# A change to a kernel

A Trainium2 kernel in Tile for eight cores. Each change is traced through the code before it is run; then its result is given, and at the end why.

## The kernel

This version passes the check below.

~~~python
from concourse import mybir
F32 = mybir.dt.float32
BF16 = mybir.dt.bfloat16
FP16 = mybir.dt.float16
U32 = mybir.dt.uint32
ALU = mybir.AluOpType
ACT = mybir.ActivationFunctionType
AX = mybir.AxisListType
ALL = [list(range(8))]
CORES = ("core_a", "core_b", "hbm")
EPS = 1e-5
def input_shard_spec():
    return {
        "L0_attn_states": (CORES, None, None),
        "L0_ffn_ln_g": (CORES, None),
        "L0_ffn_ln_b": (CORES, None),
        "L0_ffn_w1": (CORES, None, None),
        "L0_ffn_b1": (CORES, None),
        "L0_ffn_w2": (CORES, None, None),
    }
def kernel(tc, ins, outs):
    nc = tc.nc
    out = outs[0]
    V, S, G, T = nc.vector, nc.scalar, nc.gpsimd, nc.tensor
    with tc.sbuf_pool(name="const", bufs=1) as cp, \
         tc.sbuf_pool(name="work", bufs=2) as wp, \
         tc.psum_pool(name="bk", bufs=1) as bkp, \
         tc.manual_schedule():
        def bank(shape, dtype, name, tag):
            return bkp.tile(shape, dtype, name=name, tag=tag)
        x_sb = cp.tile([128, 2, 128], BF16, name="x_sb")
        nc.sync.dma_start(out=x_sb[:], in_=ins["L0_attn_states"][0].rearrange("(t p) d -> p t d", p=128))
        wqkv = [cp.tile([128, 1024], BF16, name="w" + n) for n in "qkv"]
        nc.scalar.dma_start(out=wqkv[0][:], in_=ins["L0_attn_Wq"][:, :])
        nc.sync.dma_start(out=wqkv[1][:], in_=ins["L0_attn_Wk"][:, :])
        nc.scalar.dma_start(out=wqkv[2][:], in_=ins["L0_attn_Wv"][:, :])
        w1n = cp.tile([128, 4, 128], BF16, name="w1n")
        nc.sync.dma_start(out=w1n[:], in_=ins["L0_ffn_w1"][0].rearrange("(p b) d -> p b d", b=4))
        gb = cp.tile([128, 128], BF16, name="gb")
        nc.sync.dma_start(out=gb[:], in_=ins["L0_ffn_ln_g"][0:1, :].to_broadcast([128, 128]))
        lb = cp.tile([128, 128], BF16, name="lb")
        nc.sync.dma_start(out=lb[:], in_=ins["L0_ffn_ln_b"][0:1, :].to_broadcast([128, 128]))
        w2n = cp.tile([128, 512], BF16, name="w2n")
        nc.sync.dma_start(out=w2n[:], in_=ins["L0_ffn_w2"][0])
        b1n = cp.tile([128, 4], BF16, name="b1n")
        nc.sync.dma_start(out=b1n[:], in_=ins["L0_ffn_b1"][0].rearrange("(p b) -> p b", b=4))
        cen = cp.tile([8, 128], BF16, name="cen")
        nc.sync.dma_start(out=cen[:], in_=ins["L0_ffn_centroids"][:, :])
        wo = cp.tile([128, 4, 2, 128], BF16, name="wo")
        nc.sync.dma_start(out=wo[:], in_=ins["L0_attn_Wo"].rearrange("(g i j) d -> i g j d", i=128, j=2))
        bo = cp.tile([1, 128], BF16, name="bo")
        nc.sync.dma_start(out=bo[:], in_=ins["L0_attn_bo"][:].unsqueeze(0))
        b2n = cp.tile([8, 128], BF16, name="b2n")
        nc.sync.dma_start(out=b2n[:], in_=ins["L0_ffn_b2"][:, :])
        brow = cp.tile([128, 128], BF16, name="brow")
        bvr = cp.tile([128, 512], BF16, name="bvr")
        def load_bias(g):
            nc.gpsimd.dma_start(out=brow[32 * g:32 * g + 4, :],
                                in_=ins["L0_attn_b" + "qk"[g // 2]][(g % 2) * 512:(g % 2) * 512 + 512].rearrange("(b p) -> b p", p=128))
        load_bias(0)
        load_bias(1)
        warm = cp.tile([128, 512], BF16, name="warm")
        V.memset(warm[:], 0.0)
        identf = cp.tile([128, 128], F32, name="identf")
        V.memset(identf[:], 0.0)
        selg = cp.tile([128, 4, 4], F32, name="selg")
        V.memset(selg[:], 0.0)
        G.affine_select(out=identf[:], in_=identf[:], compare_op=ALU.not_equal, fill=1.0, base=0,
                        pattern=[[-1, 128]], channel_multiplier=1)
        G.affine_select(out=selg[:], in_=selg[:], compare_op=ALU.not_equal, fill=1.0, base=0,
                        pattern=[[-32, 4], [-1, 4]], channel_multiplier=1)
        load_bias(2)
        load_bias(3)
        for g in range(2):
            nc.gpsimd.dma_start(out=bvr[32 * g:32 * g + 1, :], in_=ins["L0_attn_bv"][g * 512:(g + 1) * 512].unsqueeze(0))
        iota8 = cp.tile([128, 8], F32, name="iota8")
        G.iota(iota8[:], pattern=[[1, 8]], base=0, channel_multiplier=0, allow_small_or_imprecise_dtypes=True)
        tiny = cp.tile([128, 1], F32, name="tiny")
        V.memset(tiny[:], 0.0)
        S.activation(out=tiny[:], in_=tiny[:], func=ACT.Tanh)
        ones = cp.tile([128, 128], BF16, name="ones")
        V.memset(ones[:], 1.0)
        nhalf = cp.tile([128, 2], F32, name="nhalf")
        V.memset(nhalf[:], -0.5)
        vv = cp.tile([128, 2, 16, 66], FP16, name="vv")
        V.memset(vv[:, :, :, 64:66], 1.0)
        cmask = cp.tile([128, 2, 128], FP16, name="cmask")
        V.memset(cmask[:], 1.0)
        G.affine_select(out=cmask[:], in_=cmask[:], compare_op=ALU.is_ge, fill=0.0, base=0,
                        pattern=[[0, 2], [1, 128]], channel_multiplier=-1)
        identb = cp.tile([128, 128], BF16, name="identb")
        V.tensor_copy(identb[:], identf[:])
        sel4 = cp.tile([128, 4], F32, name="sel4")
        V.reduce_sum(sel4[:], selg[:].rearrange("p g b -> p b g"), axis=AX.X)
        sel = cp.tile([128, 4, 128], BF16, name="sel")
        V.tensor_copy(sel[:], sel4[:].unsqueeze(2).to_broadcast([128, 4, 128]))
        identh = cp.tile([128, 128], FP16, name="identh")
        def dummy(dst, n, cols=512):
            for _ in range(n):
                T.matmul(dst[:, 0:cols], lhsT=warm[:, 0:128], rhs=warm[:, 0:cols], start=True, stop=True)
        pw = bank([128, 512], F32, "pw", "ye")
        dummy(pw, 6)
        xT = cp.tile([128, 256], BF16, name="xT")
        for t in range(2):
            pst = bank([128, 128], BF16, "pst", ("av", "pt")[t])
            T.transpose(pst[:], x_sb[:, t, :], identb[:])
            V.tensor_copy(xT[:, t * 128:(t + 1) * 128], pst[:])
        V.tensor_copy(identh[:], identf[:])
        qT = cp.tile([128, 8, 256], FP16, name="qT")
        kT = cp.tile([128, 8, 256], FP16, name="kT")
        def tsl(t):
            return slice(t * 128, (t + 1) * 128)
        def proj_qk(t, i, tag):
            ps = bkp.tile([128, 8, 128], F32, name="ps", tag=tag)
            for h in range(2):
                g = i * 2 + h
                T.matmul(ps[:, h * 4:h * 4 + 4, :], lhsT=brow[32 * g:32 * g + 4, :], rhs=sel[32 * g:32 * g + 4, :, :],
                         start=True, stop=False)
            for b in range(8):
                T.matmul(ps[:, b, :], lhsT=wqkv[i][:, b * 128:(b + 1) * 128], rhs=xT[:, tsl(t)],
                         start=False, stop=(b % 4 == 3))
            S.activation(out=(qT, kT)[i][:, :, tsl(t)], in_=ps[:], func=ACT.Tanh)
        def proj_v(t, tag):
            ps = bkp.tile([128, 1024], F32, name="ps", tag=tag)
            for h in range(2):
                T.matmul(ps[:, h * 512:(h + 1) * 512], lhsT=ones[32 * h:32 * h + 1, :], rhs=bvr[32 * h:32 * h + 1, :], start=True, stop=False)
            for h in range(2):
                T.matmul(ps[:, h * 512:(h + 1) * 512], lhsT=xT[:, tsl(t)], rhs=wqkv[2][:, h * 512:(h + 1) * 512], start=False, stop=True)
            S.activation(out=vv[:, t, :, 0:64], in_=ps[:].rearrange("p (h d) -> p h d", d=64), func=ACT.Tanh)
        cT = cp.tile([128, 8], F32, name="cT")
        def prep_centroids():
            cs = cp.tile([8, 1], F32, name="cs")
            V.reduce_sum(cs[:], cen[:], axis=AX.X)
            V.tensor_scalar(out=cs[:], in0=cs[:], scalar1=1.0 / 128, scalar2=None, op0=ALU.mult)
            cc_ = cp.tile([8, 128], F32, name="cc_")
            V.tensor_scalar(out=cc_[:], in0=cen[:], scalar1=cs[:], scalar2=None, op0=ALU.subtract)
            return cc_
        def prep_centroids_T(cc_):
            pc = bank([128, 8], F32, "pc", "pt")
            T.transpose(pc[:], cc_[:], identf[0:8, 0:8])
            V.tensor_copy(cT[:], pc[:])
        mine = cp.tile([128, 1024], BF16, name="mine")
        wall = cp.tile([128, 8, 1024], BF16, name="wall")
        w1d = cp.tile([128, 4, 128], BF16, name="w1d")
        def expert_arith():
            gs = cp.tile([128, 128], F32, name="gs")
            V.tensor_scalar(out=gs[:], in0=gb[:], scalar1=(1.0 + EPS) ** -0.5, scalar2=None, op0=ALU.mult)
            tb = cp.tile([128, 4, 128], F32, name="tb")
            G.tensor_tensor(out=tb[:], in0=w1n[:], in1=lb[:].unsqueeze(1).to_broadcast([128, 4, 128]), op=ALU.mult)
            tg = cp.tile([128, 4, 128], F32, name="tg")
            V.tensor_tensor(out=tg[:], in0=w1n[:], in1=gs[:].unsqueeze(1).to_broadcast([128, 4, 128]), op=ALU.mult)
            V.tensor_tensor(out=w1d[:], in0=tg[:], in1=tg[:, :, 0:1].to_broadcast([128, 4, 128]), op=ALU.subtract)
            bsum = cp.tile([128, 4], F32, name="bsum")
            V.reduce_sum(bsum[:], tb[:], axis=AX.X)
            V.tensor_tensor(out=w1d[:, :, 0], in0=bsum[:], in1=b1n[:], op=ALU.add)
        def expert_T(src, o, tag):
            pt = bank([128, 512], BF16, "ptw", tag)
            for b in range(4):
                T.transpose(pt[:, b * 128:(b + 1) * 128], src[:, b, :], identb[:])
            V.tensor_copy(mine[:, o:o + 512], pt[:])
        def expert_send():
            with tc.collective(replica_groups=ALL, shared_outs=[wall[:]], sems=1) as cc:
                (recv,) = cc.sems
                inc = cc.remote_dma_broadcast_einops(wall[:], mine[:], remote_sem=recv, repeat="R p f -> S p R f")
                cc.wait_inc(recv, inc, acquire=[wall[:]])
        P, ctx, ctxT, PP = {}, {}, {}, {}
        for t in range(2):
            P[t] = cp.tile([128, 16, t + 1, 128], FP16, name=f"P{t}")
            ctx[t] = cp.tile([128, 16, 64], FP16, name=f"ctx{t}")
            ctxT[t] = cp.tile([128, 8, 128], FP16, name=f"ctxT{t}")
        rcall = cp.tile([128, 32], F32, name="rcall")
        def scores(t, c, tag):
            nk = t + 1
            ng = 8 // nk
            ps = bkp.tile([128, 2, ng // 2, nk, 128], F32, name="ps", tag=tag)
            for j in range(ng):
                h = c * ng + j
                pr = slice((h % 2) * 64, (h % 2) * 64 + 64)
                for k in range(nk):
                    T.matmul(ps[:, h % 2, j // 2, k, :], lhsT=kT[pr, h // 2, tsl(k)], rhs=qT[pr, h // 2, tsl(t)],
                             start=True, stop=True)
            return ps
        def exp(t, c, ps, lo, hi):
            ng = 8 // (t + 1)
            S.activation(out=P[t][:, c * ng + lo:c * ng + hi, :, :].rearrange("p (a b) k q -> p b a (k q)", b=2),
                         in_=ps[:, :, lo // 2:hi // 2].rearrange("p b a k q -> p b a (k q)"), func=ACT.Exp, scale=0.125)
        def mask4(t, g):
            dg = P[t][:, g * 4:g * 4 + 4, t, :]
            G.affine_select(out=dg, in_=dg, compare_op=ALU.is_ge, fill=0.0, base=0,
                            pattern=[[0, 4], [1, 128]], channel_multiplier=-1)
        def mask2(t, p):
            dg = P[t][:, p * 2:p * 2 + 2, t, :]
            V.tensor_tensor(out=dg, in0=dg, in1=cmask[:], op=ALU.mult)
        def av(t, h0, n):
            a = bank([128, n, 66], F32, "av", "av")
            for j in range(n):
                for k in range(t + 1):
                    T.matmul(a[:, j, 0:65], lhsT=P[t][:, h0 + j, k, :], rhs=vv[:, k, h0 + j, 0:65], start=(k == 0), stop=(k == t))
            return a
        def av_norm(t, h0, n, a):
            rc = rcall[:, t * 16 + h0:t * 16 + h0 + n]
            V.reciprocal(rc, a[:, :, 64])
            V.tensor_tensor(out=ctx[t][:, h0:h0 + n, :], in0=a[:, :, 0:64],
                            in1=rc.unsqueeze(2).to_broadcast([128, n, 64]), op=ALU.mult)
        def ctx_T(t, g):
            cv = ctx[t][:, g * 4:g * 4 + 4, :].rearrange("p h d -> p (h d)").rearrange("p (i j) -> p j i", j=2)
            pt = bank([128, 2, 128], FP16, "pt", "pt")
            for j in range(2):
                T.transpose(pt[:, j, :], cv[:, j, :], identh[:])
            V.tensor_copy(ctxT[t][:, g * 2:g * 2 + 2, :], pt[:])
        zt = {}
        def out_mm(t, po, g):
            if g == 0:
                T.matmul(po[:], lhsT=ones[0:1, :], rhs=bo[0:1, :], start=True, stop=False)
            for p in (g * 2, g * 2 + 1):
                T.matmul(po[:], lhsT=ctxT[t][:, p, :], rhs=wo[:, g, p % 2, :], start=False, stop=(p == 7))
        def out_z(t, po):
            zt[t] = z = wp.tile([128, 2, 128], F32, name="z", tag="z")
            S.activation(out=z[:, 0, :], in_=po[:], func=ACT.Tanh)
        def out_mmT(t, po):
            T.matmul(po[:], lhsT=bo[0:1, :], rhs=ones[0:1, :], start=True, stop=False)
            for p in range(8):
                T.matmul(po[:], lhsT=wo[:, p // 2, p % 2, :], rhs=ctxT[t][:, p, :], start=False, stop=(p == 7))
        def out_zT(t, po):
            z = zt[t]
            S.activation(out=z[:, 1, :], in_=po[:], func=ACT.Tanh)
            G.tensor_tensor(out=z[:, 1, :], in0=z[:, 1, :], in1=xT[:, tsl(t)], op=ALU.add)
        F = [dict() for _ in range(2)]
        final = [cp.tile([128, 128], BF16, name=f"final{t}") for t in range(2)]
        def stats(t):
            f = F[t]
            z = zt[t]
            V.tensor_tensor(out=z[:, 0, :], in0=z[:, 0, :], in1=x_sb[:, t, :], op=ALU.add)
            st = wp.tile([128, 6], F32, name="st", tag="st")
            V.bn_stats(st[:], z[:, 0, :])
            mv = f["mv"] = wp.tile([128, 2], F32, name="mv", tag="mv")
            V.bn_aggr(mv[:], st[:])
            r = f["r"] = wp.tile([128, 2], F32, name="r", tag="r")
            ve = wp.tile([128, 2], F32, name="ve", tag="ve")
            V.tensor_scalar(out=ve[:, 1:2], in0=mv[:, 1:2], scalar1=EPS * EPS / (1.0 + EPS), scalar2=None, op0=ALU.add)
            G.tensor_tensor(out=r[:, 1:2], in0=ve[:, 1:2], in1=nhalf[:, 1:2], op=ALU.pow)
            V.tensor_scalar(out=ve[:, 0:1], in0=mv[:, 1:2], scalar1=EPS, scalar2=None, op0=ALU.add)
            G.tensor_tensor(out=r[:, 0:1], in0=ve[:, 0:1], in1=nhalf[:, 0:1], op=ALU.pow)
            xh = f["xh"] = wp.tile([128, 128], FP16, name="xh", tag="xh")
            V.memset(xh[:, 0:1], 1.0)
        def xhat(t):
            f = F[t]
            V.tensor_scalar(out=f["xh"][:, 1:128], in0=zt[t][:, 0, 1:128], scalar1=f["mv"][:, 0:1], scalar2=f["r"][:, 1:2],
                            op0=ALU.subtract, op1=ALU.mult)
        def xhat_T(t):
            f = F[t]
            px = bank([128, 128], FP16, "px", "pt")
            T.transpose(px[:], f["xh"][:], identh[:])
            xhT = f["xhT"] = wp.tile([128, 128], FP16, name="xhT", tag="xhT")
            V.tensor_copy(xhT[:], px[:])
        def affinity(t):
            f = F[t]
            pa = bank([128, 8], F32, "pa", "pt")
            T.matmul(pa[:], lhsT=zt[t][:, 1, :], rhs=cT[:], start=True, stop=True)
            aff = wp.tile([128, 8], F32, name="aff", tag="aff")
            V.tensor_copy(aff[:], pa[:])
            mx = f["mx"] = wp.tile([128, 8], F32, name="mx", tag="mx")
            V.max(mx[:], aff[:])
            ix = wp.tile([128, 8], U32, name="ix", tag="ix")
            V.max_index(ix[:], mx[:], aff[:])
            mask = f["mask"] = wp.tile([128, 8], F32, name="mask", tag="mask")
            V.tensor_scalar(out=mask[:], in0=iota8[:], scalar1=ix[:, 0:1], scalar2=None, op0=ALU.is_equal)
        def alpha(t):
            f = F[t]
            r, mv = f["r"], f["mv"]
            al = f["al"] = wp.tile([128, 1], F32, name="al", tag="al")
            V.tensor_tensor(out=al[:], in0=f["mx"][:, 0:1], in1=r[:, 0:1], op=ALU.mult)
            S.activation(out=al[:], in_=al[:], func=ACT.Tanh, scale=0.5)
            V.tensor_scalar(out=al[:], in0=al[:], scalar1=0.5, scalar2=0.5, op0=ALU.mult, op1=ALU.add)
            am = f["am"] = wp.tile([128, 8], F32, name="am", tag="am")
            V.tensor_scalar(out=am[:], in0=f["mask"][:], scalar1=al[:], scalar2=None, op0=ALU.mult)
        def skip(t):
            f = F[t]
            r2 = wp.tile([128, 1], F32, name="r2", tag="r2")
            G.tensor_scalar(out=r2[:], in0=f["r"][:, 0:1], scalar1=2.0, scalar2=None, op0=ALU.mult)
            f["x2"] = x2 = wp.tile([128, 128], F32, name="x2", tag="x2")
            G.tensor_scalar(out=x2[:], in0=zt[t][:, 0, :], scalar1=f["mv"][:, 0:1], scalar2=r2[:], op0=ALU.subtract, op1=ALU.mult)
        def xmask(t, es, eng):
            f = F[t]
            xe = f.setdefault("xe", None) or wp.tile([128, 8, 128], FP16, name="xe", tag="xe", bufs=1)
            f["xe"] = xe
            for e in es:
                if eng is S:
                    S.activation(out=xe[:, e, :], in_=f["xh"][:], func=ACT.Copy, scale=f["mask"][:, e:e + 1])
                else:
                    eng.tensor_scalar(out=xe[:, e, :], in0=f["xh"][:], scalar1=f["mask"][:, e:e + 1], scalar2=None, op0=ALU.mult)
        def xmask_T(t, c):
            f = F[t]
            xm = f.setdefault("xm", None) or wp.tile([128, 8, 128], FP16, name="xm", tag="xm", bufs=1)
            f["xm"] = xm
            pt = bank([128, 4, 128], FP16, "ptx", "pt")
            for j in range(4):
                T.transpose(pt[:, j, :], f["xe"][:, c * 4 + j, :], identh[:])
            V.tensor_copy(xm[:, c * 4:c * 4 + 4, :], pt[:])
        def residual(t):
            f = F[t]
            pm = bank([8, 128], F32, "pm", "pt")
            T.transpose(pm[:], f["am"][:], identf[:])
            mT = wp.tile([8, 128], BF16, name="mT", tag="mT")
            V.tensor_copy(mT[:], pm[:])
            pb = bank([128, 128], F32, "pb", "pt")
            T.matmul(pb[:], lhsT=mT[:], rhs=b2n[:], start=True, stop=True)
            acc = f["acc"] = wp.tile([128, 128], F32, name="acc", tag="acc")
            V.tensor_tensor(out=acc[:], in0=pb[:], in1=f["x2"][:], op=ALU.add)
        def up(t, e, ph, eng):
            src = F[t]["xm"][:, e, :] if "xm" in F[t] else F[t]["xhT"][:]
            for j in range(4):
                T.matmul(ph[:, j, :], lhsT=wall[:, e, j * 128:(j + 1) * 128], rhs=src, start=True, stop=True)
            hh = wp.tile([128, 4, 128], BF16, name="hh", tag="hh", bufs=4)
            F[t][e] = hh
            if eng is None:
                S.activation(out=hh[:, 0:2], in_=ph[:, 0:2], func=ACT.Relu)
                V.tensor_scalar(out=hh[:, 2:4], in0=ph[:, 2:4], scalar1=0.0, scalar2=None, op0=ALU.max)
            elif eng is S:
                S.activation(out=hh[:], in_=ph, func=ACT.Relu)
            else:
                V.tensor_scalar(out=hh[:], in0=ph, scalar1=0.0, scalar2=None, op0=ALU.max)
        def down(t, e, py, first=True, last=True):
            hh = F[t][e]
            for j in range(4):
                T.matmul(py, lhsT=hh[:, j, :], rhs=wall[:, e, 512 + j * 128:512 + (j + 1) * 128],
                         start=(first and j == 0), stop=(last and j == 3))
            F[t]["y", e] = py
        def accum(t, e, sc=None):
            f = F[t]
            sc = f["am"][:, e:e + 1] if sc is None else sc
            V.scalar_tensor_tensor(out=f["acc"][:], in0=f["y", e], scalar=sc, in1=f["acc"][:], op0=ALU.mult, op1=ALU.add)
        def finish(t):
            f = F[t]
            st = wp.tile([128, 6], F32, name="st2", tag="st2")
            V.bn_stats(st[:], f["acc"][:])
            mv = wp.tile([128, 2], F32, name="mv2", tag="mv2")
            V.bn_aggr(mv[:], st[:])
            r3 = wp.tile([128, 1], F32, name="r3", tag="r3")
            V.tensor_scalar(out=mv[:, 1:2], in0=mv[:, 1:2], scalar1=EPS, scalar2=None, op0=ALU.add)
            G.tensor_tensor(out=r3[:], in0=mv[:, 1:2], in1=nhalf[:, 0:1], op=ALU.pow)
            V.tensor_scalar(out=final[t][:], in0=f["acc"][:], scalar1=mv[:, 0:1], scalar2=r3[:], op0=ALU.subtract, op1=ALU.mult)
        every = [cp.tile([128, 8, 128], BF16, name=f"every{t}") for t in range(2)]
        def gather(t):
            with tc.collective(replica_groups=ALL, shared_outs=[every[t][:]], sems=1) as cc:
                (recv,) = cc.sems
                inc = cc.remote_dma_broadcast_einops(every[t][:], final[t][:], remote_sem=recv, repeat="R p f -> S p R f")
                cc.wait_inc(recv, inc, acquire=[every[t][:]])
            nc.sync.dma_start(out=out[:, t * 128:(t + 1) * 128, :].rearrange("r p d -> p r d"), in_=every[t][:])
        proj_qk(0, 0, "A")
        proj_qk(0, 1, "B")
        expert_arith()
        proj_v(0, "A")
        expert_T(w2n[:].rearrange("p (f b) -> p b f", b=4), 512, "ph")
        pw = bank([128, 512], F32, "pw", "ye")
        cc_ = prep_centroids()
        dummy(pw, 2)
        sc = scores(0, 0, "B")
        exp(0, 0, sc, 0, 8)
        mask4(0, 0)
        mask4(0, 1)
        dummy(pw, 3)
        sc = scores(0, 1, "A")
        exp(0, 1, sc, 0, 8)
        mask4(0, 2)
        mask4(0, 3)
        expert_T(w1d[:], 0, "ph")
        expert_send()
        dummy(pw, 2)
        proj_qk(1, 0, "B")
        prep_centroids_T(cc_)
        a = av(0, 0, 4)
        av_norm(0, 0, 4, a)
        proj_qk(1, 1, "A")
        ctx_T(0, 0)
        a = av(0, 4, 4)
        av_norm(0, 4, 4, a)
        proj_v(1, "B")
        ctx_T(0, 1)
        a = av(0, 8, 4)
        av_norm(0, 8, 4, a)
        sc = scores(1, 0, "A")
        exp(1, 0, sc, 0, 4)
        mask4(1, 0)
        ctx_T(0, 2)
        a = av(0, 12, 4)
        av_norm(0, 12, 4, a)
        po0 = bank([128, 128], F32, "po0", "ye")
        for g in range(3):
            out_mm(0, po0, g)
        sc = scores(1, 1, "B")
        exp(1, 1, sc, 0, 4)
        mask4(1, 1)
        ctx_T(0, 3)
        a = av(1, 0, 4)
        av_norm(1, 0, 4, a)
        out_mm(0, po0, 3)
        out_z(0, po0)
        stats(0)
        sc = scores(1, 2, "A")
        po0T = bank([128, 128], F32, "po0T", "ph")
        out_mmT(0, po0T)
        exp(1, 2, sc, 0, 4)
        out_zT(0, po0T)
        ctx_T(1, 0)
        a = av(1, 4, 4)
        av_norm(1, 4, 4, a)
        sc = scores(1, 3, "B")
        exp(1, 3, sc, 0, 2)
        exp(1, 3, sc, 2, 4)
        mask4(1, 2)
        xhat(0)
        affinity(0)
        ctx_T(1, 1)
        po1 = bank([128, 128], F32, "po1", "ye")
        out_mm(1, po1, 0)
        a = av(1, 8, 4)
        av_norm(1, 8, 4, a)
        xmask(0, range(0, 4), V)
        out_mm(1, po1, 1)
        ctx_T(1, 2)
        mask2(1, 6)
        mask2(1, 7)
        a = av(1, 12, 4)
        av_norm(1, 12, 4, a)
        xmask_T(0, 0)
        out_mm(1, po1, 2)
        ctx_T(1, 3)
        xmask(0, range(4, 8), V)
        phA = bkp.tile([128, 2, 4, 128], F32, name="phA", tag="A")
        py0 = bank([128, 128], F32, "py0", "av")[:]
        out_mm(1, po1, 3)
        up(0, 0, phA[:, 0], S)
        out_z(1, po1)
        po1T = bank([128, 128], F32, "po1T", "ph")
        out_mmT(1, po1T)
        out_zT(1, po1T)
        xmask_T(0, 1)
        stats(1)
        alpha(0)
        up(0, 1, phA[:, 1], S)
        down(0, 0, py0, True, False)
        skip(0)
        up(0, 2, phA[:, 0], S)
        down(0, 1, py0, False, False)
        xhat(1)
        up(0, 3, phA[:, 1], S)
        xhat_T(1)
        affinity(1)
        down(0, 2, py0, False, False)
        up(0, 4, phA[:, 0], S)
        residual(0)
        down(0, 3, py0, False, False)
        phB = bkp.tile([128, 2, 4, 128], F32, name="phB", tag="B")
        def ph2(e):
            return (phB[:, 0], phB[:, 1], phA[:, 0], phA[:, 1])[e % 4]
        def y1(e):
            return bank([128, 128], F32, "y1", ("ye", "pt", "ph", "av")[e % 4])[:]
        up(0, 5, phB[:, 0], S)
        down(0, 4, py0, False, False)
        up(0, 6, phB[:, 1], S)
        down(0, 5, py0, False, False)
        up(0, 7, phA[:, 1], S)
        down(0, 6, py0, False, False)
        alpha(1)
        skip(1)
        up(1, 0, ph2(0), S)
        down(0, 7, py0, False, True)
        up(1, 1, ph2(1), V)
        residual(1)
        accum(0, 7, F[0]["al"][:])
        finish(0)
        up(1, 2, ph2(2), S)
        down(1, 0, y1(0))
        accum(1, 0)
        up(1, 3, ph2(3), S)
        down(1, 1, y1(1))
        accum(1, 1)
        gather(0)
        for e in range(2, 6):
            up(1, e + 2, ph2(e + 2), None if e == 5 else S)
            down(1, e, y1(e))
            accum(1, e)
        for e in range(6, 8):
            down(1, e, y1(e))
            accum(1, e)
        finish(1)
        gather(1)
~~~

## The check

Each version is built for the chip and then run in the instruction-level simulator with its race detector on. The run must end, and the outputs must be finite and agree with the reference within bounds. A version can fail by a data race, a semaphore race, a deadlock, NaN or inf, wrong values, a read of memory that it has not written, or a refusal by the build. The simulator fills memory that was never written with NaN and refuses most reads of bytes that still belong to an earlier tile. Tile gives a tile its slot at its first write; tiles of one tag take their slots in the order in which the code first writes them, while other ready work may be reordered; a deadlock over slots is found when the kernel is built. The race detector takes semaphore waits and drains, with what follows from them, as order. Queue order serves between TensorE's matmuls and transposes, except in the row-tile case below; on another engine it does not order a compute instruction's write after an earlier compute instruction's read, whatever the distance. It also counts as data races, when nothing orders them, two engines on one PSUM bank and 32-partition quadrant, reads included; two matmuls from different row tiles of one tiling mode into one bank and quadrant; and two Pool instructions in which different Q7 cores both read or both write the same 16 partitions, the cores being counted from each operand's start partition. A wait on an engine's compute instruction covers its earlier compute instructions. Most reads of SBUF or PSUM bytes last written under another tensor's name are refused, padding included.

## Change 1, to the kernel above

~~~diff
--- before.py
+++ after.py
@@ -28,10 +28,16 @@
          tc.manual_schedule():
         def bank(shape, dtype, name, tag):
             return bkp.tile(shape, dtype, name=name, tag=tag)
+        brow = cp.tile([128, 128], BF16, name="brow")
+        bvr = cp.tile([128, 512], BF16, name="bvr")
+        def load_bias(eng, g):
+            eng.dma_start(out=brow[32 * g:32 * g + 4, :],
+                                in_=ins["L0_attn_b" + "qk"[g // 2]][(g % 2) * 512:(g % 2) * 512 + 512].rearrange("(b p) -> b p", p=128))
         x_sb = cp.tile([128, 2, 128], BF16, name="x_sb")
         nc.sync.dma_start(out=x_sb[:], in_=ins["L0_attn_states"][0].rearrange("(t p) d -> p t d", p=128))
         wqkv = [cp.tile([128, 1024], BF16, name="w" + n) for n in "qkv"]
         nc.scalar.dma_start(out=wqkv[0][:], in_=ins["L0_attn_Wq"][:, :])
+        load_bias(nc.sync, 1)
         nc.sync.dma_start(out=wqkv[1][:], in_=ins["L0_attn_Wk"][:, :])
         nc.scalar.dma_start(out=wqkv[2][:], in_=ins["L0_attn_Wv"][:, :])
         w1n = cp.tile([128, 4, 128], BF16, name="w1n")
@@ -52,13 +58,9 @@
         nc.sync.dma_start(out=bo[:], in_=ins["L0_attn_bo"][:].unsqueeze(0))
         b2n = cp.tile([8, 128], BF16, name="b2n")
         nc.sync.dma_start(out=b2n[:], in_=ins["L0_ffn_b2"][:, :])
-        brow = cp.tile([128, 128], BF16, name="brow")
-        bvr = cp.tile([128, 512], BF16, name="bvr")
-        def load_bias(g):
-            nc.gpsimd.dma_start(out=brow[32 * g:32 * g + 4, :],
-                                in_=ins["L0_attn_b" + "qk"[g // 2]][(g % 2) * 512:(g % 2) * 512 + 512].rearrange("(b p) -> b p", p=128))
-        load_bias(0)
-        load_bias(1)
+        load_bias(nc.gpsimd, 0)
+        load_bias(nc.gpsimd, 2)
+        load_bias(nc.gpsimd, 3)
         warm = cp.tile([128, 512], BF16, name="warm")
         V.memset(warm[:], 0.0)
         identf = cp.tile([128, 128], F32, name="identf")
@@ -69,8 +71,6 @@
                         pattern=[[-1, 128]], channel_multiplier=1)
         G.affine_select(out=selg[:], in_=selg[:], compare_op=ALU.not_equal, fill=1.0, base=0,
                         pattern=[[-32, 4], [-1, 4]], channel_multiplier=1)
-        load_bias(2)
-        load_bias(3)
         for g in range(2):
             nc.gpsimd.dma_start(out=bvr[32 * g:32 * g + 1, :], in_=ins["L0_attn_bv"][g * 512:(g + 1) * 512].unsqueeze(0))
         iota8 = cp.tile([128, 8], F32, name="iota8")
@@ -103,6 +103,8 @@
         xT = cp.tile([128, 256], BF16, name="xT")
         for t in range(2):
             pst = bank([128, 128], BF16, "pst", ("av", "pt")[t])
+            if t == 1:
+                dummy(pw, 1)
             T.transpose(pst[:], x_sb[:, t, :], identb[:])
             V.tensor_copy(xT[:, t * 128:(t + 1) * 128], pst[:])
         V.tensor_copy(identh[:], identf[:])
@@ -350,9 +352,10 @@
         proj_qk(0, 0, "A")
         proj_qk(0, 1, "B")
         expert_arith()
+        pw = bank([128, 512], F32, "pw", "ye")
+        dummy(pw, 2)
         proj_v(0, "A")
         expert_T(w2n[:].rearrange("p (f b) -> p b f", b=4), 512, "ph")
-        pw = bank([128, 512], F32, "pw", "ye")
         cc_ = prep_centroids()
         dummy(pw, 2)
         sc = scores(0, 0, "B")
~~~

### Trace

1. The hunks, in the diff's order.
   - Hunk 1: `brow` and `bvr` are created ahead of `x_sb`, `load_bias` takes an engine, and `load_bias(nc.sync, 1)` stands between the `wq` and `wk` loads. It touches `brow` rows 32 to 35.
   - Hunk 2: the old definitions and calls for groups 0 and 1 go. `load_bias(nc.gpsimd, 0)`, `2` and `3` come before the `warm` memset.
   - Hunk 3: the late calls for groups 2 and 3, which stood after the two `affine_select`s, go.
   - Hunk 4: `dummy(pw, 1)` is issued before the second x transpose. It touches tag "ye"; the transpose uses tag "pt".
   - Hunk 5: the second `pw` tile of tag "ye" is created before `proj_v(0, "A")`, with two extra dummies.

2. Who writes `brow` before its first read? Group 0 is loaded by gpsimd into rows 0–3, group 1 by sync into rows 32–35, group 2 by gpsimd into rows 64–67 and group 3 by gpsimd into rows 96–99. Each occurs exactly once. The reader is `lhsT=brow[32 * g:32 * g + 4, :]` with g = i*2+h: `proj_qk(0, 0)` reads groups 0 and 1, and `proj_qk(0, 1)` reads groups 2 and 3. Every row that is read is loaded under the name `brow`, and every load precedes its read in code order. Rows 4–31 and their like stay unwritten, and no matmul names them.

3. Are the indices right? Group 1 takes `"qk"[0]`, so bq, elements 512 to 1023, arranged as 4 rows of 128. Group 2 takes bk 0 to 511 and group 3 takes bk 512 to 1023. These are the slices of the old function; only the issuing engine is a parameter. `proj_qk` at i=0, h=1 reads rows 32–35 for blocks 4–7, which matches.

4. Is the transfer legal on sync? The Trainium skill's DMA page ties casting and accumulation during a DMA to the gpsimd path, so a bias of another dtype would be refused on sync. The dtype of `L0_attn_bq` is not printed. `L0_attn_bo`, `L0_ffn_b1` and `L0_ffn_b2` already go through sync into BF16 tiles, as do all weights, so a BF16 bq follows the same pattern. The destination steps partitions in dim 0 only, four rows of 256 contiguous bytes, and the outer dim of 4 on both sides gives four engines. That is far below 65,535 descriptors, with no transpose. This closes, short of certainty about the unseen dtype.

5. Can the matmul read `brow` before the sync load lands? The writers now sit on two DMA paths, and queue order between them gives nothing. The skill's DMA page says only the full semaphore increment shows that the data has landed. The kernel writes no wait here: Tile records the write to rows 32–35 and the read of the same rows, and emits the wait on that DMA. `tc.manual_schedule()` fixes order, while dependencies such as `x_sb` to its transpose have no handwritten wait either and rest on the same tracking. The four writes cover disjoint partitions, so there is no write against a write.

6. Does moving the gpsimd loads harm Pool? The Pool order is now load 0, load 2, load 3, `affine_select` on `identf`, `affine_select` on `selg`, then two `bvr` loads. The three loads read DRAM and write `brow`; the selects touch `identf` and `selg`, each after its V memset. They share no bytes. None of the loads waits on a Pool result, so the earlier position cannot block. The `bvr` loads keep their place, and `bvr` has only moved its creation, which costs no slot before the first write.

7. Do the sync and scalar queues stall? The added sync DMA has no predecessor in `brow`, so it waits on nothing but its own bookkeeping. The `wk` load comes behind it. Nothing on sync waits for a compute result this early, so no cycle forms.

8. The dummy inside the transpose loop. At t=0: `pst` in "av", transpose, copy. At t=1: `pst` in "pt" is created, then `dummy(pw, 1)`, then the transpose. The tile() call takes no slot, so the dummy between it and the first write changes nothing for "pt". The dummy is `T.matmul(dst[:, 0:512], lhsT=warm[:, 0:128], rhs=warm[:, 0:512], start=True, stop=True)`: 512 fp32, exactly one 2 KiB bank, with BF16 operands from SBUF. `warm` was memset by V and read by the six earlier dummies. The "ye" bank is neither the "av" bank that V is copying from nor the "pt" bank.

9. Could the slots of "ye" deadlock? The sequence of tiles is first `pw` (6+1 dummies), second `pw` (2+2+3+2 dummies), then `po0`. The first has no reader; its last accessor is the dummy at t=1, on TensorE, well before `proj_qk(0, 0)`. The second is first written after `proj_qk(0, 1)`, so its release condition is behind it in program order. After the rebinding, every later call uses the second tile, and the old creation line is gone. The last `dummy(pw, 2)` stands before `proj_qk(1, 0)`, and `po0` is first written much later. No old `pw` is touched after its successor takes the bank.

10. TensorE order around the two new dummies: `proj_qk(0, 0)` in A, `proj_qk(0, 1)` in B, dummies in "ye", then `proj_v(0)` in A. `proj_v` waits for S to finish the Tanh of A, which depends only on earlier matmuls. The dummies wait for no V or S work. Row tiles: the dummies use all 128 rows, and all earlier writers of that bank do likewise, so no second row tile meets in it. The bits left in the bank are cleared when `po0` opens with `start=True` over 128 partitions.

11. Numbers and space: the tags A and B take two banks each, and av, pt, ph and ye one each, eight in all, unchanged. No SBUF tile is added. The dummies' result, zero, is never read, so no output value changes.

12. Weighing: no certain fault was found. The riskiest new access is the sync write of `brow[32:36]` against the group 1 matmul of `proj_qk(0, 0)`; it is closed by the wait that Tile derives from the overlapping rows of that tile, with the dtype supported by the sibling load of `bo`. The expectation is that the version runs to the end with the same values.

Verdict before the run: it passes the check (chance of passing: 94 in 100).

### Result

The version passed the check.

## Why change 1 passed

A near version read memory that it had not written, or went out of bounds:

~~~text
concourse.bass_interp.WorkerFailure: Worker process crashed during simulation: 1 (exit code 1), 2 (exit code 1), 3 (exit code 1), 4 (exit code 1), 6 (exit code 1), 7 (exit code 1), 8 (exit code 1)
Worker 1 raised ValueError: brow_131: access pattern [[4096, 2], [1, 512]] at element offset 0, with 2-byte elements, spans bytes [0, 1024) of each partition, counted from the tensor's first byte there, but the tensor's bytes there are [0, 256). On trn2 a run past the end does not wrap into the next partition: it lands on whatever is allocated after the tensor in the same one. Keep the access inside the tensor, or allocate one tensor that covers the whole range
[cut]
~~~

From that version to this one (the hunks that bear on the fault; 3 others are left out):

~~~diff
--- before.py
+++ after.py
@@ -29,8 +29,14 @@
         def bank(shape, dtype, name, tag):
             return bkp.tile(shape, dtype, name=name, tag=tag)
+        brow = cp.tile([128, 128], BF16, name="brow")
+        bvr = cp.tile([128, 512], BF16, name="bvr")
+        def load_bias(eng, g):
+            eng.dma_start(out=brow[32 * g:32 * g + 4, :],
+                                in_=ins["L0_attn_b" + "qk"[g // 2]][(g % 2) * 512:(g % 2) * 512 + 512].rearrange("(b p) -> b p", p=128))
         x_sb = cp.tile([128, 2, 128], BF16, name="x_sb")
         nc.sync.dma_start(out=x_sb[:], in_=ins["L0_attn_states"][0].rearrange("(t p) d -> p t d", p=128))
         wqkv = [cp.tile([128, 1024], BF16, name="w" + n) for n in "qkv"]
         nc.scalar.dma_start(out=wqkv[0][:], in_=ins["L0_attn_Wq"][:, :])
+        load_bias(nc.sync, 1)
         nc.sync.dma_start(out=wqkv[1][:], in_=ins["L0_attn_Wk"][:, :])
         nc.scalar.dma_start(out=wqkv[2][:], in_=ins["L0_attn_Wv"][:, :])
@@ -53,9 +59,7 @@
         b2n = cp.tile([8, 128], BF16, name="b2n")
         nc.sync.dma_start(out=b2n[:], in_=ins["L0_ffn_b2"][:, :])
-        brow = cp.tile([128, 128], BF16, name="brow")
-        bvr = cp.tile([128, 512], BF16, name="bvr")
-        for i in range(2):
-            nc.gpsimd.dma_start(out=brow[64 * i:64 * i + 64, :].rearrange("(h p) f -> h p f", p=32)[:, 0:4, :],
-                                in_=ins["L0_attn_b" + "qk"[i]].rearrange("(h b p) -> h b p", b=4, p=128))
+        load_bias(nc.gpsimd, 0)
+        load_bias(nc.gpsimd, 2)
+        load_bias(nc.gpsimd, 3)
         warm = cp.tile([128, 512], BF16, name="warm")
         V.memset(warm[:], 0.0)
~~~

The likeliest place to break was the way the bias rows reach `brow` partitions 0, 32, 64 and 96. The change keeps one DMA per group: `eng.dma_start(out=brow[32 * g:32 * g + 4, :]` steps single rows in dim 0, four partitions of 128 BF16 elements, 256 bytes each, inside the tensor.

The near version fetched two groups per DMA with `brow[64 * i:64 * i + 64, :].rearrange("(h p) f -> h p f", p=32)[:, 0:4, :]`. There h, of step 32 rows, takes dim 0, and the four partitions fall into a later dim. The message shows exactly that: `[[4096, 2], [1, 512]]`, where 4096 = 32 × 128 and 512 = 4 × 128, at offset 0, so i = 0. It spans 1024 bytes where the row has 256.

The deciding rule stands in the message, and the Trainium skill's DMA page agrees: partitions come from dim 0 only, and later steps run on inside the row.

The sync load of group 1 is ordered before its matmul by the wait Tile derives from the shared rows of `brow`. The moved `pw` reuses tag "ye" after the last dummy of the first `pw`.

On a chip. No chip run of this version is shown, and a pass in the simulator leaves that open.

The trace in hindsight. Step 4 decided it: its words that the destination steps partitions "in dim 0 only, four rows of 256 contiguous bytes" are the property whose loss stopped the near version. Step 5 closes the new queue pairing and step 9 the slot order of tag "ye". Recounted: 6 + 1 dummies on the first `pw`, 2 + 2 + 3 + 2 on the second, and eight PSUM banks all agree with the code. One clause is false: step 4 says that all weights go through sync, while `wqkv[0]` and `wqkv[2]` are loaded by `nc.scalar.dma_start`; the sync loads of `bo`, `b1n` and `b2n` carry its argument without that clause. Step 4 rested on the unprinted dtype of `L0_attn_bq`, inferred from sibling loads; the pass settles that the build accepts that load on sync.

To carry over. When bias rows bound for spaced partitions are loaded or merged into fewer DMAs, check that the SBUF side reaches every partition through dim 0, and that no later dim runs past the row's bytes.
